# A change to a kernel

A Trainium2 kernel in raw Bass. Each change is traced through the code before it is run; then its result is given, and at the end why.

## The inputs

From the reference program:

~~~python
kernel_name = 'mk_macaron_d1_jaxref_r8_966a44'
_drawn_inputs = setup_inputs
def setup_inputs(seed: int=0):
    np.random.seed(seed)
    _w = jnp.asarray
    def _L0_attn_setup():
        import jax, jax.numpy as jnp
        import numpy as np
        HIDDEN = 256
        KEY_DIM = 256
        NUM_HEADS = 16
        EPS = 1e-05
        def rms_norm(x, w, eps=EPS):
            ms = jnp.mean(x * x, axis=-1, keepdims=True)
            return x * jax.lax.rsqrt(ms + eps) * w
        key = jax.random.key(seed)
        ks = jax.random.split(key, 6)
        bound = 1.0 / np.sqrt(HIDDEN)
        x = jax.random.normal(ks[0], (2, 256, HIDDEN), dtype=jnp.float32)
        rms_w = jnp.ones((HIDDEN,), dtype=jnp.float32)
        Wq = jax.random.uniform(ks[1], (HIDDEN, KEY_DIM), jnp.float32, -bound, bound)
        Wk = jax.random.uniform(ks[2], (HIDDEN, KEY_DIM), jnp.float32, -bound, bound)
        Wv = jax.random.uniform(ks[3], (HIDDEN, KEY_DIM), jnp.float32, -bound, bound)
        Wo = jax.random.uniform(ks[4], (KEY_DIM, HIDDEN), jnp.float32, -bound, bound)
        return {'x': x, 'rms_w': rms_w, 'Wq': Wq, 'Wk': Wk, 'Wv': Wv, 'Wo': Wo}
    _L0_attn_in = _L0_attn_setup()
    def _L0_ffn_setup():
        import jax, jax.numpy as jnp
        import numpy as np
        B, S, D, FF, E = (4, 256, 256, 1024, 2)
        key = jax.random.key(seed)
        k0, k1, k2, k3, k4 = jax.random.split(key, 5)
        s = 0.02
        return {'hidden_states': jax.random.normal(k0, (B, S, D), jnp.float32), 'gate_w': jax.random.normal(k1, (E, D), jnp.float32) * s, 'w_gate': jax.random.normal(k2, (E, FF, D), jnp.float32) * s, 'w_up': jax.random.normal(k3, (E, FF, D), jnp.float32) * s, 'w_down': jax.random.normal(k4, (E, D, FF), jnp.float32) * s}
    _L0_ffn_in = _L0_ffn_setup()
    _d = {'L0_attn_x': _L0_attn_in['x'], 'L0_attn_rms_w': _L0_attn_in['rms_w'], 'L0_attn_Wq': _L0_attn_in['Wq'], 'L0_attn_Wk': _L0_attn_in['Wk'], 'L0_attn_Wv': _L0_attn_in['Wv'], 'L0_attn_Wo': _L0_attn_in['Wo'], 'L0_ffn_gate_w': _L0_ffn_in['gate_w'], 'L0_ffn_w_gate': _L0_ffn_in['w_gate'], 'L0_ffn_w_up': _L0_ffn_in['w_up'], 'L0_ffn_w_down': _L0_ffn_in['w_down']}
    _x0 = _d['L0_attn_x']
    _d['L0_attn_x'] = jax.random.normal(jax.random.fold_in(jax.random.key(seed), 1), (8, 512, 256), dtype=_x0.dtype)
    del _x0
    return _d
def setup_inputs(seed=0):
    import zlib
    import numpy as np
    out = dict(_drawn_inputs(seed))
    spreads = {'L0_attn_rms_w': (1.0, 0.6)}
    factors = {'L0_attn_Wq': 8.0,
     'L0_attn_Wk': 8.0,
     'L0_attn_Wv': 2.836,
     'L0_attn_Wo': 2.777,
     'L0_ffn_gate_w': 5.196,
     'L0_ffn_w_gate': 3.817,
     'L0_ffn_w_up': 3.774,
     'L0_ffn_w_down': 3.773}
    for name, (base, spread) in spreads.items():
        noise = np.random.default_rng([zlib.crc32(name.encode()), seed]).standard_normal(out[name].shape)
        drawn = base * np.exp(spread * noise) if base else spread * noise
        out[name] = jnp.asarray(drawn.astype(out[name].dtype))
    for name, factor in factors.items():
        out[name] = (out[name] * factor).astype(out[name].dtype)
    return out
~~~

## The kernel

This version passes the check below. Parts that the changes do not touch are left out, as marked.

~~~python
from contextlib import ExitStack
import concourse.bass as bass
from concourse import mybir
F32 = mybir.dt.float32
F32R = mybir.dt.float32r
BF16 = mybir.dt.bfloat16
F16 = mybir.dt.float16
ALU = mybir.AluOpType
ACT = mybir.ActivationFunctionType
P = 128
B, S, D = 8, 512, 256
E, FF = 2, 1024
H = 16
HD = D // H
T = S // P
KB = D // P
FB = FF // P
UNITS = E * FB
EPS = 1e-5
QSCALE = -1.0 / 16.0
HUGE = 3e38
TWO_ONES = 1.0 + 0x3F80 / 2**23
QPART = [0, 1, 2, 0, 1, 0]
KPART = [0, 0, 0, 1, 1, 2]
ROWS = HD * len(QPART)
VW = 3 * HD + 1
FILLS = 3 * H
GROUPS = 2
HG = H // GROUPS
PER_SLOT = 5
WQ, WK, WV, WO = 0, D, 2 * D, 3 * D
PIECES = 3 * E + 1
STAGES = 4
S_FILLS = [[(3, 0)], [(2, 0), (0, 384)], [(1, 0)]]
ST_FILLS = [[(0, 0)], [(1, 0), (3, 384)], [(2, 0)]]
ST_WIDTH = [512, 512, 256]
DVE_LINKS = {"start": 8, "A0": 0, "A": 28, "B0": 14, "B": 14, "B7": 6}
POOL_LINKS = {"start": 5, "A0": 0, "A": 1, "B0": 6, "B": 6, "B7": 5}
def half_a(k, ffn, attend):
    extra = [[] for _ in range(UNITS)]
    fills = []
    if attend:
        for f in range(FILLS + 2):
            now = []
            if f < FILLS:
                now += [("scores_t", f), ("exp", f), ("causal", f)]
            if 1 <= f <= FILLS:
                now += [("p_split", f - 1)]
            if f >= 2:
                now += [("pv", f - 2)]
                if (f - 2) % (3 * HG) == 3 * HG - 1:
                    now += [("o_norm", (f - 2) // (3 * HG))]
            fills.append(now)
        extra[12] += [("transpose", "o")]
        extra[13] += [("out_proj", 0), ("out_proj", 1), ("stats", "second"), ("norm", "second")]
        extra[14] += [("transpose", "second"), ("route_a", "second")]
        extra[15] += [("route_b", "second")]
    if ffn and isinstance(k, int) and k == 0:
        for n, s in ((2, 0), (3, 2), (4, 3), (5, 5), (6, 6)):
            extra[s] += [("weights", n)]
    return steps("A", k, ffn, extra, fills, 1)
def half_b(k, ffn, project, ahead):
    extra = [[] for _ in range(UNITS)]
    fills = []
    if project:
        extra[0] += [("stats", "attn"), ("norm", "attn")]
        extra[1] += [("transpose", "attn")]
        extra[2] += [("proj", 0), ("proj", 1), ("proj_rest", 0), ("proj_rest", 1), ("qk_in", 0)]
        extra[3] += [("proj", 2), ("proj", 3), ("proj_rest", 2), ("proj_rest", 3), ("qk_in", 1)]
        extra[4] += [("proj", 4), ("proj", 5), ("proj_rest", 4), ("proj_rest", 5)]
        fills = [[("scores", f)] for f in range(FILLS)]
        if ahead:
            extra[8] += [("stats", "first"), ("norm", "first")]
            extra[9] += [("transpose", "first"), ("route_a", "first")]
            extra[10] += [("route_b", "first")]
        extra[15] += [("row_max", 0)]
    return steps("B", k, ffn, extra, fills, 5)
def steps(half, k, ffn, extra, fills, first):
    out = []
    fills = list(fills)
    pending = not (isinstance(k, int) and (half, k) in (("A", 0), ("A", 1), ("B", B)))
    for s in range(UNITS):
        def fill():
            if s >= first and fills:
                out.extend(fills.pop(0))
        down = s > 0 and ffn or s == 0 and pending
        for kb in range(KB):
            if ffn:
                out.append(("gate", s, kb))
            if kb == 0:
                fill()
        for kb in range(KB):
            if ffn:
                out.append(("up", s, kb))
            fill()
        for i in range(T):
            if down:
                out.append(("down", s - 1, i))
            if i % 2:
                fill()
        if down and s in (0, FB):
            out.append(("x_update", s - 1))
        out.extend(extra[s])
        if ffn:
            out.append(("h_split", s))
    while fills:
        out.extend(fills.pop(0))
    return out
class Round:
    def __init__(self, k):
        self.k = k
        self.fixed = isinstance(k, int)
        self.first = self.fixed and k == 0
        self.last = self.fixed and k == B
    def unit(self, half):
        if half == "A":
            return 0 if self.first else 32 * self.k - 16
        return 240 if self.last else 16 if self.first else 32 * self.k
    def batch(self, half):
        return self.k - 1 if half == "A" else self.k
    def transposed(self, what):
        if what == "first":
            return 2 if self.first else 4 * self.k + 2
        if what == "attn":
            return 1 if self.first else 4 * self.k + 1
        short = 1 if self.last else 0
        return 4 * self.k - 1 - short if what == "o" else 4 * self.k - short
    def normed(self, what):
        if what == "first":
            return 2 if self.first else 3 * self.k + 2
        if what == "attn":
            return 1 if self.first else 3 * self.k + 1
        return 3 * self.k - (1 if self.last else 0)
    def routed(self, what):
        if what == "first":
            return 1 if self.first else 2 * self.k + 1
        return 2 * self.k - (1 if self.last else 0)
class Start(Round):
    def __init__(self):
        Round.__init__(self, 0)
    def transposed(self, what):
        return 0
    def normed(self, what):
        return 0
    def routed(self, what):
        return 0
class Links:
    def __init__(self, eng, sem, per_part):
        self.eng, self.sem, self.per = eng, sem, per_part
        self.base, self.n, self.part = 0, 0, "start"
# ... lines 151 to 157 left out
        before = p["start"]
# ... lines 159 to 167 left out
def macaron(nc, x, rms_w, gate_w, w_gate, w_up, w_down, w_attn, out):
    with ExitStack() as ctx:
        def sb(name, shape, dt):
            return ctx.enter_context(nc.sbuf_tensor(name, shape, dt))
        def sem(name):
            return ctx.enter_context(nc.semaphore(name))
# ... lines 174 to 182 left out
        x_b = sb("x_b", [P, T, D], F32)
        x_c = sb("x_c", [P, T, D], F32)
# ... lines 185 to 191 left out
        qt = sb("qt", [P, H, S], BF16)
        kt = sb("kt", [P, H, S], BF16)
        v_parts = sb("v_parts", [P, T, H, VW], BF16)
        p_words, split_words, o_words = 2 * S, 3 * S, T * HG * VW
        area = sb("area", [P, p_words + split_words + o_words], F32)
        p_f32 = area[:, 0:p_words].rearrange("p (r n) -> p r n", r=2)
        p_f16 = area[:, p_words:p_words + split_words].bitcast(F16)
        p_hi = p_f16[:, 0:3 * S].rearrange("p (r n) -> p r n", r=3)
        p_lo = p_f16[:, 3 * S:6 * S].rearrange("p (r n) -> p r n", r=3)
        o_raw = area[:, p_words + split_words:].rearrange("p (i h c) -> p i h c", i=T, h=HG)
        xn = area[:, 0:T * D].rearrange("p (i d) -> p i d", i=T)
        rest = area[:, 0:2 * S].rearrange("p (r n) -> p r n", r=2)
        qk_parts = area[:, 2 * S:2 * S + 6 * S].bitcast(BF16).rearrange("p (c r n) -> p c r n", c=4, r=3)
        ident = sb("ident", [P, P], F32)
        mask = sb("mask", [P, S], BF16)
        w_diff = sb("w_diff", [P, 2, D], F32)
        rms_col = sb("rms_col", [P, KB], F32)
        minus_half = sb("minus_half", [P, T], F32)
        bn6 = sb("bn6", [P, T, 6], F32)
        mean_var = sb("mean_var", [P, T, 2], F32)
        rstd = sb("rstd", [P, T], F32)
        rms_scale = sb("rms_scale", [P, T], F32)
        tmp_pool = sb("tmp_pool", [P, T], F32)
        dlogit = sb("dlogit", [P, T], F32)
        neg_abs = sb("neg_abs", [P, T], F32)
        e_abs = sb("e_abs", [P, T], F32)
        prob = sb("prob", [P, T], F32)
        coef_a = sb("coef_a", [P, E, T], F32)
        coef_b = sb("coef_b", [P, E, T], F32)
        row_min = sb("row_min", [P, P], F32)
        max_parts = sb("max_parts", [P, 3, P], BF16)
        junk = w_diff[:, 1, :]
        recip = sb("recip", [P, T, HG], F32)
        ps_g = ctx.enter_context(nc.psum_tensor("ps_g", [P, S], F32))
        ps_u = ctx.enter_context(nc.psum_tensor("ps_u", [P, S], F32))
        ps_y = ctx.enter_context(nc.psum_tensor("ps_y", [P, T, D], F32))
        ps_t = ctx.enter_context(nc.psum_tensor("ps_t", [P, KB, S], F32))
        ps_r = ctx.enter_context(nc.psum_tensor("ps_r", [P, 2, S], F32))
        ps_o = ps_t[:, 1, 0:T * VW]
        ps_m = ps_t[:, 0, 0:P]
        qk_scratch = nc.dram_tensor("qk_scratch", [4, 3, HG, HD, S], BF16, kind="Internal").ap()
        max_scratch = nc.dram_tensor("max_scratch", [3, T, H, P], BF16, kind="Internal").ap()
        w_in = [sem(f"w_in{n}") for n in range(PIECES)]
        small_in, x_in, x_out = sem("small_in"), sem("x_in"), sem("x_out")
        qk_saved, max_saved, max_in = sem("qk_saved"), sem("max_saved"), sem("max_in")
        qk_loaded = [sem(f"qk_loaded{g}") for g in range(GROUPS)]
        const_ready, ones_ready, diff_ready = sem("const_ready"), sem("ones_ready"), sem("diff_ready")
        w_hi_done, w_ready = sem("w_hi_done"), sem("w_ready")
        stats_done, rstd_done, xn_ready = sem("stats_done"), sem("rstd_done"), sem("xn_ready")
# ... lines 241 to 246 left out
        proj_done, part1_done, rest_done, part2_done, part3_done = (
            sem("proj_done"), sem("part1_done"), sem("rest_done"), sem("part2_done"), sem("part3_done"))
# ... lines 249 to 251 left out
        p_hi_done, p_lo_done, pv_done = sem("p_hi_done"), sem("p_lo_done"), sem("pv_done")
        o_copied, o_normed, wo_done, x_c_ready = sem("o_copied"), sem("o_normed"), sem("wo_done"), sem("x_c_ready")
# ... lines 254 to 262 left out
        def flat(ap):
            return ap.rearrange("p a b -> p (a b)")
        def xt_of(what):
            return (xt_a_hi, xt_a_lo) if what in ("first", "attn") else (xt_b_hi, xt_b_lo)
        def source(what):
            return {"first": x_a, "attn": x_b, "second": x_c}[what]
        def diag(ap):
            return ap.rearrange("p (a b) -> p a b", b=P)[:, 0:4:3, :]
# ... lines 271 to 303 left out
        def met(eng):
            eng.sem_inc(met_waits[eng], 1)
        def down_unit(half, r, s):
            base = r.unit("B") if half == "end" else r.unit(half)
            return base + s, s % UNITS
        @block.sync
        def _(sp):
            def batch_view(ap, n):
                return ap[bass.ds(n, 1)].rearrange("o (i p) d -> p (o i) d", p=P)
            sp.dma_start(x_a[:], batch_view(x, 0)).then_inc(x_in, 16)
            sp.dma_start(w_diff[:], gate_w.partition_broadcast(P)).then_inc(small_in, 16)
            sp.dma_start(rms_col[:], rms_w).then_inc(small_in, 16)
            for n in range(PIECES):
                if n >= STAGES:
                    sp.wait_ge(w_ready, n - STAGES + 1)
                sp.dma_start(stage[n % STAGES], flat(raw[n])).then_inc(w_in[n], 16)
            def emit(half, r, st):
                a = r.batch(half) if half != "end" else None
                if st[0] == "x_update":
                    u, s = down_unit(half, r, st[1])
                    if s != UNITS - 1:
                        return
                    if half == "B":
                        if not (r.last or r.fixed and r.k == B - 1):
                            sp.wait_ge(x_updated, 2 * pass_of(r, "A") + 2)
                            met(sp)
                            sp.dma_start(x_a[:], batch_view(x, r.k + 1)).then_inc(x_in, 16)
                    else:
                        done = 15 if half == "end" else None
                        n = B - 1 if half == "end" else r.k - 2
                        if half == "end":
                            sp.wait_ge(x_updated, 2 * (done + 1))
                        else:
                            sp.wait_ge(x_updated, 2 * (2 * r.k - 2) + 2)
                            met(sp)
                        sp.dma_start(batch_view(out, n), x_c[:]).then_inc(x_out, 16)
                elif st[0] == "proj_rest" and st[1] < 4:
                    c = st[1]
                    sp.wait_ge(part3_done, 6 * a + c + 1)
                    sp.dma_start(qk_scratch[c].rearrange("r h d t -> (h d) r t"),
                                 qk_parts[:, c]).then_inc(qk_saved, 16)
                elif st[0] == "qk_in":
                    g = st[1]
                    sp.wait_ge(qk_saved, 16 * (4 * a + 2 * g + 2))
                    met(sp)
                    if g == 0:
                        if r.first:
                            sp.wait_ge(w_ready, PIECES)
                        else:
                            sp.wait_ge(st_done, FILLS * a)
                    for n in range(len(QPART)):
                        rows = slice(HD * n, HD * n + HD)
                        heads = slice(HG * g, HG * g + HG)
                        sp.dma_start(qt[rows, heads, :], qk_scratch[2 * g, QPART[n]].rearrange(
                            "h d t -> d h t")).then_inc(qk_loaded[g], 16)
                        sp.dma_start(kt[rows, heads, :], qk_scratch[2 * g + 1, KPART[n]].rearrange(
                            "h d t -> d h t")).then_inc(qk_loaded[g], 16)
                elif st[0] == "row_max":
                    sp.wait_ge(max_parts_done, a + 1)
                    sp.dma_start(max_scratch.rearrange("r i h s -> (i h) r s"),
                                 max_parts[0:T * H]).then_inc(max_saved, 16)
                    sp.wait_ge(max_saved, 16 * (a + 1))
                    for n in range(3):
                        sp.dma_start(qt[ROWS + n:ROWS + n + 1].rearrange("o h (i s) -> o h i s", i=T),
                                     max_scratch[n:n + 1].rearrange("o i h s -> o h i s")
                                     ).then_inc(max_in, 16)
# ... lines 370 to 372 left out
        def _(pool):
            link = Links(pool, pool_link, POOL_LINKS)
            link(pool.memset(ident[:], 0.0))
            link(pool.affine_select(out=ident[:], in_=ident[:], compare_op=ALU.not_equal, fill=1.0,
                                    base=0, pattern=[[-1, P]], channel_multiplier=1))
            link(pool.memset(mask[:], 0.0))
            link(pool.affine_select(out=mask[:, S - P:S], in_=mask[:, S - P:S], compare_op=ALU.is_ge,
                                    fill=HUGE, base=0, pattern=[[-1, P]], channel_multiplier=1))
            pool.memset(minus_half[:], -0.5)
            pool.memset(v_parts[:], 1.0)
            pool.memset(row_min[:], 0.0).then_inc(const_ready, 1)
            pool.wait_ge(const_ready, 1)
            def emit(half, r, st):
                if st[0] == "stats":
                    n = r.normed(st[1])
                    pool.wait_ge(stats_done, n + 1)
                    met(pool)
                    var = mean_var[:, :, 1]
                    link(pool.tensor_scalar(tmp_pool[:], var, EPS, None, ALU.add))
                    ins = pool.tensor_tensor(rstd[:], tmp_pool[:], minus_half[:], ALU.pow)
                    if st[1] == "attn":
                        link(ins)
                        link(pool.tensor_tensor(tmp_pool[:], rstd[:], rstd[:], ALU.mult))
                        link(pool.tensor_tensor(tmp_pool[:], tmp_pool[:], var, ALU.mult))
                        met(pool)
                        link(pool.tensor_scalar(tmp_pool[:], tmp_pool[:], EPS, None, ALU.add))
                        ins = pool.tensor_tensor(rms_scale[:], tmp_pool[:], minus_half[:], ALU.pow)
                    ins.then_inc(rstd_done, 1)
                elif st[0] == "weights" and st[1] == PIECES - 1:
                    pool.wait_ge(w_ready, PIECES)
                    pool.wait_ge(h_lo_done, 12)
                    pool.memset(kt[ROWS:ROWS + 3].bitcast(F32), TWO_ONES).then_inc(ones_ready, 1)
                    pool.wait_ge(ones_ready, 1)
                elif st[0] == "h_split":
                    u = r.unit(half) + st[1]
                    pool.wait_ge(h_hi_done, u + 1)
                    for c in (slice(0, S // 2), slice(S // 2, S)):
                        pool.tensor_tensor(h_lo[:, c], hid[:, st[1] % 2, c], h_hi[:, c].bitcast(F32),
                                           ALU.subtract).then_inc(h_lo_done, 1)
                elif st[0] == "causal":
                    f = st[1]
                    pool.wait_ge(exp_done, FILLS * r.batch(half) + f + 1)
                    met(pool)
                    p = p_f32[:, f % 2, :]
                    p = diag(p) if f % 3 == 1 else p[:, 0:P]
                    pool.affine_select(out=p, in_=p, compare_op=ALU.is_ge, fill=0.0, base=0,
                                       pattern=[[0, 2], [1, P]] if f % 3 == 1 else [[1, P]],
                                       channel_multiplier=-1).then_inc(causal_done, 1)
            for st in start_stages:
                emit("start", Start(), st)
            run(pool, emit, link.enter)
        @block.scalar
        def _(act):
            def emit(half, r, st):
                what = st[0]
                if what == "weights":
                    n = st[1]
                    act.wait_ge(w_in[n], 16)
                    act.activation(flat(split[n][0]), stage[n % STAGES], ACT.Copy).then_inc(w_hi_done, 1)
                elif what == "transpose":
                    n = r.transposed(st[1])
                    if half == "start" or r.first and st[1] == "attn":
                        act.wait_ge(small_in, 32)
                    for kb in range(KB):
                        act.wait_ge(t_done, 2 * n + kb + 1)
                        scale = rms_col[:, kb:kb + 1] if st[1] == "attn" else 1.0
                        act.activation(xt_of(st[1])[0][:, kb, :], ps_t[:, kb, :], ACT.Copy,
# ... lines 440 to 464 left out
                elif what == "proj_rest":
# ... lines 466 to 469 left out
                    else:
                        act.activation(v_parts[:, 2 * (c - 4):2 * (c - 4) + 2, :, HD:2 * HD],
                                       rest[:, c % 2, :].rearrange("p (i h d) -> p i h d", i=2, h=H),
                                       ACT.Copy).then_inc(part2_done, 1)
                elif what == "exp":
                    a, f = r.batch(half), st[1]
                    act.wait_ge(st_done, FILLS * a + f + 1)
                    if f >= 2 or not (r.fixed and r.k == 1):
                        act.wait_ge(p_lo_done, FILLS * a + f - 1)
                    n = ST_WIDTH[f % 3]
                    act.activation(p_f32[:, f % 2, 0:n], ps_r[:, f % 2, 0:n], ACT.Exp,
                                   scale=-1.0).then_inc(exp_done, 1)
                elif what == "p_split" and st[1] % 3:
                    a, f = r.batch(half), st[1]
                    act.wait_ge(causal_done, FILLS * a + f + 1)
                    if f >= 3 or not (r.fixed and r.k == 1):
                        act.wait_ge(pv_done, FILLS * a + f - 2)
                    n = ST_WIDTH[f % 3]
                    act.activation(p_hi[:, f % 3, 0:n], p_f32[:, f % 2, 0:n], ACT.Copy).then_inc(p_hi_done, 1)
                elif what == "pv" and st[1] % 3 == 2:
                    a, h = r.batch(half), st[1] // 3
                    act.wait_ge(pv_done, FILLS * a + 3 * h + 3)
                    if h % HG == 0:
                        act.wait_ge(o_normed, 2 * a + h // HG)
                    act.activation(o_raw[:, :, h % HG, :], ps_o.rearrange("p (i c) -> p i c", i=T),
                                   ACT.Copy).then_inc(o_copied, 1)
            for st in start_stages:
                emit("start", Start(), st)
            run(act, emit)
        @block.vector
        def _(dve):
            link = Links(dve, dve_link, DVE_LINKS)
            dve.wait_ge(small_in, 32)
            dve.tensor_tensor(w_diff[:, 0, :], w_diff[:, 0, :], w_diff[:, 1, :],
                              ALU.subtract).then_inc(diff_ready, 1)
            dve.wait_ge(diff_ready, 1)
            def emit(half, r, st):
                what = st[0]
# ... lines 508 to 512 left out
                elif what == "stats":
# ... lines 514 to 524 left out
                    for i in range(T):
                        ins = dve.bn_aggr(mean_var[:, i, :], bn6[:, i, :])
                    ins.then_inc(stats_done, 1)
                elif what == "norm":
                    src = source(st[1])
                    dve.wait_ge(stats_done, r.normed(st[1]) + 1)
                    dve.wait_ge(rstd_done, r.normed(st[1]) + 1)
                    if st[1] == "second":
                        dve.wait_ge(p_lo_done, FILLS * (r.batch(half) + 1))
                    elif st[1] == "first" and half == "B":
                        dve.wait_ge(part3_done, 6 * r.batch(half) + 6)
                    for i in range(T):
                        ins = dve.tensor_scalar(xn[:, i, :], src[:, i, :], mean_var[:, i, 0:1],
                                                rstd[:, i:i + 1], ALU.subtract, ALU.mult)
                    if st[1] == "attn":
                        link(ins)
                        link(dve.tensor_tensor(flat(x_b[:]), flat(x_b[:]), flat(xn), ALU.add))
                        for i in range(T):
                            ins = dve.tensor_scalar(xn[:, i, :], xn[:, i, :], rms_scale[:, i:i + 1], None,
                                                    ALU.mult)
                    ins.then_inc(xn_ready, 1)
                elif what == "transpose":
                    n = r.transposed(st[1])
                    hi, lo = xt_of(st[1])
# ... lines 549 to 558 left out
                elif what == "route_a":
                    dve.wait_ge(xn_ready, r.normed(st[1]) + 1)
                    for i in range(T):
                        link(dve.tensor_tensor_reduce(junk, xn[:, i, :], w_diff[:, 0, :], 1.0, 0.0,
                                                      ALU.mult, ALU.add, dlogit[:, i:i + 1]))
                    dve.scalar_tensor_tensor(out=neg_abs[:], in0=dlogit[:], scalar=-1.0, in1=dlogit[:],
                                             op0=ALU.mult, op1=ALU.min).then_inc(dlogit_done, 1)
                elif what == "route_b":
                    coef = coef_a if st[1] == "first" else coef_b
# ... lines 568 to 642 left out
                elif what == "row_max":
                    a = r.batch(half)
                    m = ps_m[0:T * H]
                    parts, left = max_parts[0:T * H], w_diff[0:T * H, 1, 0:P]
                    dve.wait_ge(mt_done, a + 1)
                    link(dve.tensor_scalar(parts[:, 0, :], m, -1.0, None, ALU.mult))
                    link(dve.scalar_tensor_tensor(out=left, in0=m, scalar=-1.0, in1=parts[:, 0, :],
# ... lines 650 to 653 left out
                elif what == "p_split":
                    a, f = r.batch(half), st[1]
                    n = ST_WIDTH[f % 3]
                    if f % 3:
                        dve.wait_ge(p_hi_done, 2 * H * a + 2 * (f // 3) + f % 3)
                    else:
                        dve.wait_ge(causal_done, FILLS * a + f + 1)
                        if f or not (r.fixed and r.k == 1):
                            dve.wait_ge(pv_done, FILLS * a + f - 2)
                        link(dve.tensor_copy(p_hi[:, 0, 0:n], p_f32[:, f % 2, 0:n]))
                    dve.tensor_tensor(p_lo[:, f % 3, 0:n], p_f32[:, f % 2, 0:n], p_hi[:, f % 3, 0:n],
                                      ALU.subtract).then_inc(p_lo_done, 1)
                elif what == "o_norm":
                    a, g = r.batch(half), st[1]
                    dve.wait_ge(o_copied, H * a + HG * (g + 1))
                    if g == 0 and not (r.fixed and r.k == 1):
                        dve.wait_ge(x_out, 16 * a)
                    o = x_c[:, :, HD * HG * g:HD * HG * (g + 1)].rearrange("p i (h d) -> p i h d", h=HG)
                    dve.tensor_tensor(o, o_raw[:, :, :, 0:HD], o_raw[:, :, :, HD:2 * HD], ALU.add)
                    link(dve.reciprocal(recip[:], o_raw[:, :, :, 3 * HD]))
                    link(dve.tensor_tensor(o, o, o_raw[:, :, :, 2 * HD:3 * HD], ALU.add))
                    dve.tensor_tensor(o, o, recip[:].unsqueeze(3).to_broadcast([P, T, HG, HD]),
                                      ALU.mult).then_inc(o_normed, 1)
                elif what == "out_proj":
                    a, g = r.batch(half), st[1]
# ... lines 679 to 691 left out
        def _(pe):
# ... lines 693 to 700 left out
            def emit(half, r, st):
                what = st[0]
                if what == "transpose":
                    n = r.transposed(st[1])
                    if st[1] == "o":
                        pe.wait_ge(o_normed, 2 * r.batch(half) + 2)
                        src = x_c
                    else:
                        pe.wait_ge(xn_ready, r.normed(st[1]) + 1)
                        src = xn
                    if half == "start":
# ... lines 712 to 819 left out
                elif what == "pv":
# ... lines 821 to 827 left out
                    for j, at in ST_FILLS[f % 3]:
                        for i in range(j, T):
                            for p in (p_hi, p_lo):
                                ins = pe.matmul(ps_o[:, i * VW:(i + 1) * VW],
                                                p[:, f % 3, at + (i - j) * P:at + (i - j + 1) * P],
                                                v_parts[:, j, h, :],
                                                start=(f % 3 == 0 and i == 0 and p is p_hi),
                                                stop=(f % 3 == 2), skip_group_check=True)
                    ins.then_inc(pv_done, 1)
                elif what == "out_proj":
                    a, g = r.batch(half), st[1]
# ... lines 839 to 852 left out
def kernel(L0_attn_x, L0_attn_rms_w, L0_attn_Wq, L0_attn_Wk, L0_attn_Wv, L0_attn_Wo, L0_ffn_gate_w,
# ... lines 854 to 861 left out
    attn = np.concatenate([np.asarray(w) for w in (L0_attn_Wq, L0_attn_Wk, L0_attn_Wv, L0_attn_Wo)], axis=1)
# ... lines 863 to 872 left out
    args = [nc.dram_tensor(n, a.shape, mybir.dt.from_np(a.dtype), kind="ExternalInput").ap()
            for n, a in arrays.items()]
    args.append(nc.dram_tensor("out", (B, S, D), F32, kind="ExternalOutput").ap())
# ... lines 876 to 879 left out
~~~

## The check

Each version is built for the chip and then run in the instruction-level simulator with its race detector on. The run must end, and the outputs must be finite and agree with the reference within bounds. A version can fail by a data race, a semaphore race, a deadlock, NaN or inf, wrong values, a read of memory that it has not written, or a refusal by the build. The simulator fills memory that was never written with NaN and refuses most reads of bytes that still belong to an earlier tile.

## Change 1, to the kernel above

~~~diff
--- before.py
+++ after.py
@@ -27,84 +27,93 @@
 FILLS = 3 * H
 GROUPS = 2
 HG = H // GROUPS
-PER_SLOT = 5
+OG = 4
 WQ, WK, WV, WO = 0, D, 2 * D, 3 * D
 PIECES = 3 * E + 1
 STAGES = 4
 S_FILLS = [[(3, 0)], [(2, 0), (0, 384)], [(1, 0)]]
 ST_FILLS = [[(0, 0)], [(1, 0), (3, 384)], [(2, 0)]]
 ST_WIDTH = [512, 512, 256]
-DVE_LINKS = {"start": 8, "A0": 0, "A": 28, "B0": 14, "B": 14, "B7": 6}
-POOL_LINKS = {"start": 5, "A0": 0, "A": 1, "B0": 6, "B": 6, "B7": 5}
+DVE_LINKS = {"start": 8, "A0": 0, "A": 32, "B0": 13, "B": 13, "B7": 5}
+POOL_LINKS = {"start": 7, "A0": 0, "A": 3, "B0": 13, "B": 13, "B7": 10}
 def half_a(k, ffn, attend):
-    extra = [[] for _ in range(UNITS)]
-    fills = []
+    plan = {}
     if attend:
-        for f in range(FILLS + 2):
+        fills = []
+        for f in range(FILLS + 3):
             now = []
             if f < FILLS:
                 now += [("scores_t", f), ("exp", f), ("causal", f)]
-            if 1 <= f <= FILLS:
-                now += [("p_split", f - 1)]
-            if f >= 2:
-                now += [("pv", f - 2)]
-                if (f - 2) % (3 * HG) == 3 * HG - 1:
-                    now += [("o_norm", (f - 2) // (3 * HG))]
+            if 2 <= f < FILLS + 2:
+                now += [("p_split", f - 2)]
+            if f >= 3:
+                now += [("pv", f - 3)]
+                if (f - 3) % (3 * OG) == 3 * OG - 1:
+                    now += [("o_norm", (f - 3) // (3 * OG))]
             fills.append(now)
-        extra[12] += [("transpose", "o")]
-        extra[13] += [("out_proj", 0), ("out_proj", 1), ("stats", "second"), ("norm", "second")]
-        extra[14] += [("transpose", "second"), ("route_a", "second")]
-        extra[15] += [("route_b", "second")]
+        place(plan, A_SCORES, fills)
+        put(plan, (12, 3), ("transpose", "o"))
+        put(plan, (12, 4), ("out_proj", 0), ("out_proj", 1), ("stats", "second"))
+        put(plan, (13, 4), ("norm", "second"))
+        put(plan, (14, 2), ("transpose", "second"), ("route_a", "second"))
+        put(plan, (15, 2), ("route_b", "second"))
     if ffn and isinstance(k, int) and k == 0:
         for n, s in ((2, 0), (3, 2), (4, 3), (5, 5), (6, 6)):
-            extra[s] += [("weights", n)]
-    return steps("A", k, ffn, extra, fills, 1)
+            put(plan, (s, 4), ("weights", n))
+    return steps("A", k, ffn, plan)
 def half_b(k, ffn, project, ahead):
-    extra = [[] for _ in range(UNITS)]
-    fills = []
+    plan = {}
     if project:
-        extra[0] += [("stats", "attn"), ("norm", "attn")]
-        extra[1] += [("transpose", "attn")]
-        extra[2] += [("proj", 0), ("proj", 1), ("proj_rest", 0), ("proj_rest", 1), ("qk_in", 0)]
-        extra[3] += [("proj", 2), ("proj", 3), ("proj_rest", 2), ("proj_rest", 3), ("qk_in", 1)]
-        extra[4] += [("proj", 4), ("proj", 5), ("proj_rest", 4), ("proj_rest", 5)]
-        fills = [[("scores", f)] for f in range(FILLS)]
+        put(plan, (0, 4), ("stats", "attn"))
+        put(plan, (1, 2), ("norm", "attn"))
+        put(plan, (1, 4), ("transpose", "attn"))
+        proj = [[] for _ in range(8)]
+        for c in range(6):
+            proj[c].append(("proj", c))
+            proj[c + 1].append(("proj_rest", c))
+        proj[3].append(("qk_in", 0))
+        proj[5].append(("qk_in", 1))
+        place(plan, B_PROJ, proj)
         if ahead:
-            extra[8] += [("stats", "first"), ("norm", "first")]
-            extra[9] += [("transpose", "first"), ("route_a", "first")]
-            extra[10] += [("route_b", "first")]
-        extra[15] += [("row_max", 0)]
-    return steps("B", k, ffn, extra, fills, 5)
-def steps(half, k, ffn, extra, fills, first):
+            put(plan, (3, 0), ("stats", "first"))
+            put(plan, (4, 1), ("norm", "first"))
+            put(plan, (4, 4), ("transpose", "first"), ("route_a", "first"))
+            put(plan, (5, 1), ("route_b", "first"))
+        place(plan, B_SCORES, [[("scores", f)] for f in range(FILLS)])
+        put(plan, (15, 4), ("row_max", 0))
+    return steps("B", k, ffn, plan)
+A_SCORES, B_PROJ, B_SCORES = (1, 0), (2, 0), (5, 1)
+POINTS = 5
+def put(plan, where, *stages):
+    plan.setdefault(where, []).extend(stages)
+def place(plan, start, groups):
+    at = start[0] * POINTS + start[1]
+    for n, group in enumerate(groups):
+        where = min(at + n, UNITS * POINTS - 1)
+        put(plan, (where // POINTS, where % POINTS), *group)
+def steps(half, k, ffn, plan):
     out = []
-    fills = list(fills)
     pending = not (isinstance(k, int) and (half, k) in (("A", 0), ("A", 1), ("B", B)))
     for s in range(UNITS):
-        def fill():
-            if s >= first and fills:
-                out.extend(fills.pop(0))
-        down = s > 0 and ffn or s == 0 and pending
+        down = ffn if s else pending
         for kb in range(KB):
             if ffn:
                 out.append(("gate", s, kb))
             if kb == 0:
-                fill()
+                out.extend(plan.get((s, 0), []))
         for kb in range(KB):
             if ffn:
                 out.append(("up", s, kb))
-            fill()
+            out.extend(plan.get((s, 1 + kb), []))
         for i in range(T):
             if down:
                 out.append(("down", s - 1, i))
             if i % 2:
-                fill()
-        if down and s in (0, FB):
-            out.append(("x_update", s - 1))
-        out.extend(extra[s])
+                if down and i == T - 1 and s in (0, FB):
+                    out.append(("x_update", s - 1))
+                out.extend(plan.get((s, 3 + i // 2), []))
         if ffn:
             out.append(("h_split", s))
-    while fills:
-        out.extend(fills.pop(0))
     return out
 class Round:
     def __init__(self, k):
@@ -192,25 +201,31 @@
         qt = sb("qt", [P, H, S], BF16)
         kt = sb("kt", [P, H, S], BF16)
         v_parts = sb("v_parts", [P, T, H, VW], BF16)
-        p_words, split_words, o_words = 2 * S, 3 * S, T * HG * VW
+        p_words, split_words, o_words = 3 * S, 4 * S, T * OG * VW
         area = sb("area", [P, p_words + split_words + o_words], F32)
-        p_f32 = area[:, 0:p_words].rearrange("p (r n) -> p r n", r=2)
+        p_f32 = area[:, 0:p_words].rearrange("p (r n) -> p r n", r=3)
         p_f16 = area[:, p_words:p_words + split_words].bitcast(F16)
-        p_hi = p_f16[:, 0:3 * S].rearrange("p (r n) -> p r n", r=3)
-        p_lo = p_f16[:, 3 * S:6 * S].rearrange("p (r n) -> p r n", r=3)
-        o_raw = area[:, p_words + split_words:].rearrange("p (i h c) -> p i h c", i=T, h=HG)
+        p_hi = p_f16[:, 0:4 * S].rearrange("p (r n) -> p r n", r=4)
+        p_lo = p_f16[:, 4 * S:8 * S].rearrange("p (r n) -> p r n", r=4)
+        o_raw = area[:, p_words + split_words:].rearrange("p (i h c) -> p i h c", i=T, h=OG)
         xn = area[:, 0:T * D].rearrange("p (i d) -> p i d", i=T)
         rest = area[:, 0:2 * S].rearrange("p (r n) -> p r n", r=2)
+        max_parts = area[:, 0:3 * P // 2].bitcast(BF16).rearrange("p (r n) -> p r n", r=3)
+        max_rest = area[:, 2 * P:3 * P]
         qk_parts = area[:, 2 * S:2 * S + 6 * S].bitcast(BF16).rearrange("p (c r n) -> p c r n", c=4, r=3)
         ident = sb("ident", [P, P], F32)
         mask = sb("mask", [P, S], BF16)
-        w_diff = sb("w_diff", [P, 2, D], F32)
+        w_diff = sb("w_diff", [P, D], F32)
         rms_col = sb("rms_col", [P, KB], F32)
         minus_half = sb("minus_half", [P, T], F32)
         bn6 = sb("bn6", [P, T, 6], F32)
         mean_var = sb("mean_var", [P, T, 2], F32)
         rstd = sb("rstd", [P, T], F32)
+        shift = sb("shift", [P, T], F32)
         rms_scale = sb("rms_scale", [P, T], F32)
+        attn_scale = sb("attn_scale", [P, T], F32)
+        attn_shift = sb("attn_shift", [P, T], F32)
+        res_scale = sb("res_scale", [P, T], F32)
         tmp_pool = sb("tmp_pool", [P, T], F32)
         dlogit = sb("dlogit", [P, T], F32)
         neg_abs = sb("neg_abs", [P, T], F32)
@@ -219,9 +234,8 @@
         coef_a = sb("coef_a", [P, E, T], F32)
         coef_b = sb("coef_b", [P, E, T], F32)
         row_min = sb("row_min", [P, P], F32)
-        max_parts = sb("max_parts", [P, 3, P], BF16)
-        junk = w_diff[:, 1, :]
-        recip = sb("recip", [P, T, HG], F32)
+        junk = sb("junk", [P, D], BF16)
+        recip = sb("recip", [P, T, OG], F32)
         ps_g = ctx.enter_context(nc.psum_tensor("ps_g", [P, S], F32))
         ps_u = ctx.enter_context(nc.psum_tensor("ps_u", [P, S], F32))
         ps_y = ctx.enter_context(nc.psum_tensor("ps_y", [P, T, D], F32))
@@ -311,7 +325,7 @@
             def batch_view(ap, n):
                 return ap[bass.ds(n, 1)].rearrange("o (i p) d -> p (o i) d", p=P)
             sp.dma_start(x_a[:], batch_view(x, 0)).then_inc(x_in, 16)
-            sp.dma_start(w_diff[:], gate_w.partition_broadcast(P)).then_inc(small_in, 16)
+            sp.dma_start(x_c[:, 0:E, :], gate_w.partition_broadcast(P)).then_inc(small_in, 16)
             sp.dma_start(rms_col[:], rms_w).then_inc(small_in, 16)
             for n in range(PIECES):
                 if n >= STAGES:
@@ -389,14 +403,21 @@
                     met(pool)
                     var = mean_var[:, :, 1]
                     link(pool.tensor_scalar(tmp_pool[:], var, EPS, None, ALU.add))
-                    ins = pool.tensor_tensor(rstd[:], tmp_pool[:], minus_half[:], ALU.pow)
+                    link(pool.tensor_tensor(rstd[:], tmp_pool[:], minus_half[:], ALU.pow))
+                    met(pool)
+                    link(pool.tensor_scalar(tmp_pool[:], mean_var[:, :, 0], -1.0, None, ALU.mult))
+                    ins = pool.tensor_tensor(shift[:], tmp_pool[:], rstd[:], ALU.mult)
                     if st[1] == "attn":
                         link(ins)
                         link(pool.tensor_tensor(tmp_pool[:], rstd[:], rstd[:], ALU.mult))
                         link(pool.tensor_tensor(tmp_pool[:], tmp_pool[:], var, ALU.mult))
                         met(pool)
                         link(pool.tensor_scalar(tmp_pool[:], tmp_pool[:], EPS, None, ALU.add))
-                        ins = pool.tensor_tensor(rms_scale[:], tmp_pool[:], minus_half[:], ALU.pow)
+                        link(pool.tensor_tensor(rms_scale[:], tmp_pool[:], minus_half[:], ALU.pow))
+                        link(pool.tensor_tensor(attn_scale[:], rstd[:], rms_scale[:], ALU.mult))
+                        link(pool.tensor_tensor(attn_shift[:], shift[:], rms_scale[:], ALU.mult))
+                        met(pool)
+                        ins = pool.tensor_scalar(res_scale[:], rstd[:], 1.0, None, ALU.add)
                     ins.then_inc(rstd_done, 1)
                 elif st[0] == "weights" and st[1] == PIECES - 1:
                     pool.wait_ge(w_ready, PIECES)
@@ -413,7 +434,7 @@
                     f = st[1]
                     pool.wait_ge(exp_done, FILLS * r.batch(half) + f + 1)
                     met(pool)
-                    p = p_f32[:, f % 2, :]
+                    p = p_f32[:, f % 3, :]
                     p = diag(p) if f % 3 == 1 else p[:, 0:P]
                     pool.affine_select(out=p, in_=p, compare_op=ALU.is_ge, fill=0.0, base=0,
                                        pattern=[[0, 2], [1, P]] if f % 3 == 1 else [[1, P]],
@@ -429,6 +450,18 @@
                     n = st[1]
                     act.wait_ge(w_in[n], 16)
                     act.activation(flat(split[n][0]), stage[n % STAGES], ACT.Copy).then_inc(w_hi_done, 1)
+                elif what == "norm":
+                    n = r.normed(st[1])
+                    act.wait_ge(rstd_done, n + 1)
+                    if st[1] == "second":
+                        act.wait_ge(p_lo_done, FILLS * (r.batch(half) + 1))
+                    elif st[1] == "first" and half == "B":
+                        act.wait_ge(part3_done, 6 * r.batch(half) + 6)
+                    scale, bias = (attn_scale, attn_shift) if st[1] == "attn" else (rstd, shift)
+                    for i in range(T):
+                        ins = act.activation(xn[:, i, :], source(st[1])[:, i, :], ACT.Identity,
+                                             bias=bias[:, i:i + 1], scale=scale[:, i:i + 1])
+                    ins.then_inc(xn_ready, 1)
                 elif what == "transpose":
                     n = r.transposed(st[1])
                     if half == "start" or r.first and st[1] == "attn":
@@ -474,24 +507,24 @@
                 elif what == "exp":
                     a, f = r.batch(half), st[1]
                     act.wait_ge(st_done, FILLS * a + f + 1)
-                    if f >= 2 or not (r.fixed and r.k == 1):
-                        act.wait_ge(p_lo_done, FILLS * a + f - 1)
+                    if f >= 3 or not (r.fixed and r.k == 1):
+                        act.wait_ge(p_lo_done, FILLS * a + f - 2)
                     n = ST_WIDTH[f % 3]
-                    act.activation(p_f32[:, f % 2, 0:n], ps_r[:, f % 2, 0:n], ACT.Exp,
+                    act.activation(p_f32[:, f % 3, 0:n], ps_r[:, f % 2, 0:n], ACT.Exp,
                                    scale=-1.0).then_inc(exp_done, 1)
                 elif what == "p_split" and st[1] % 3:
                     a, f = r.batch(half), st[1]
                     act.wait_ge(causal_done, FILLS * a + f + 1)
-                    if f >= 3 or not (r.fixed and r.k == 1):
-                        act.wait_ge(pv_done, FILLS * a + f - 2)
+                    if f >= 4 or not (r.fixed and r.k == 1):
+                        act.wait_ge(pv_done, FILLS * a + f - 3)
                     n = ST_WIDTH[f % 3]
-                    act.activation(p_hi[:, f % 3, 0:n], p_f32[:, f % 2, 0:n], ACT.Copy).then_inc(p_hi_done, 1)
+                    act.activation(p_hi[:, f % 4, 0:n], p_f32[:, f % 3, 0:n], ACT.Copy).then_inc(p_hi_done, 1)
                 elif what == "pv" and st[1] % 3 == 2:
                     a, h = r.batch(half), st[1] // 3
                     act.wait_ge(pv_done, FILLS * a + 3 * h + 3)
-                    if h % HG == 0:
-                        act.wait_ge(o_normed, 2 * a + h // HG)
-                    act.activation(o_raw[:, :, h % HG, :], ps_o.rearrange("p (i c) -> p i c", i=T),
+                    if h % OG == 0:
+                        act.wait_ge(o_normed, H // OG * a + h // OG)
+                    act.activation(o_raw[:, :, h % OG, :], ps_o.rearrange("p (i c) -> p i c", i=T),
                                    ACT.Copy).then_inc(o_copied, 1)
             for st in start_stages:
                 emit("start", Start(), st)
@@ -500,8 +533,7 @@
         def _(dve):
             link = Links(dve, dve_link, DVE_LINKS)
             dve.wait_ge(small_in, 32)
-            dve.tensor_tensor(w_diff[:, 0, :], w_diff[:, 0, :], w_diff[:, 1, :],
-                              ALU.subtract).then_inc(diff_ready, 1)
+            dve.tensor_tensor(w_diff[:], x_c[:, 0, :], x_c[:, 1, :], ALU.subtract).then_inc(diff_ready, 1)
             dve.wait_ge(diff_ready, 1)
             def emit(half, r, st):
                 what = st[0]
@@ -525,24 +557,12 @@
                     for i in range(T):
                         ins = dve.bn_aggr(mean_var[:, i, :], bn6[:, i, :])
                     ins.then_inc(stats_done, 1)
-                elif what == "norm":
-                    src = source(st[1])
-                    dve.wait_ge(stats_done, r.normed(st[1]) + 1)
-                    dve.wait_ge(rstd_done, r.normed(st[1]) + 1)
-                    if st[1] == "second":
-                        dve.wait_ge(p_lo_done, FILLS * (r.batch(half) + 1))
-                    elif st[1] == "first" and half == "B":
-                        dve.wait_ge(part3_done, 6 * r.batch(half) + 6)
+                elif what == "norm" and st[1] == "attn":
+                    dve.wait_ge(xn_ready, r.normed(st[1]) + 1)
                     for i in range(T):
-                        ins = dve.tensor_scalar(xn[:, i, :], src[:, i, :], mean_var[:, i, 0:1],
-                                                rstd[:, i:i + 1], ALU.subtract, ALU.mult)
-                    if st[1] == "attn":
-                        link(ins)
-                        link(dve.tensor_tensor(flat(x_b[:]), flat(x_b[:]), flat(xn), ALU.add))
-                        for i in range(T):
-                            ins = dve.tensor_scalar(xn[:, i, :], xn[:, i, :], rms_scale[:, i:i + 1], None,
-                                                    ALU.mult)
-                    ins.then_inc(xn_ready, 1)
+                        ins = dve.tensor_scalar(x_b[:, i, :], x_b[:, i, :], res_scale[:, i:i + 1],
+                                                shift[:, i:i + 1], ALU.mult, ALU.add)
+                    link(ins)
                 elif what == "transpose":
                     n = r.transposed(st[1])
                     hi, lo = xt_of(st[1])
@@ -559,7 +579,7 @@
                 elif what == "route_a":
                     dve.wait_ge(xn_ready, r.normed(st[1]) + 1)
                     for i in range(T):
-                        link(dve.tensor_tensor_reduce(junk, xn[:, i, :], w_diff[:, 0, :], 1.0, 0.0,
+                        link(dve.tensor_tensor_reduce(junk[:], xn[:, i, :], w_diff[:], 1.0, 0.0,
                                                       ALU.mult, ALU.add, dlogit[:, i:i + 1]))
                     dve.scalar_tensor_tensor(out=neg_abs[:], in0=dlogit[:], scalar=-1.0, in1=dlogit[:],
                                              op0=ALU.mult, op1=ALU.min).then_inc(dlogit_done, 1)
@@ -643,7 +663,7 @@
                 elif what == "row_max":
                     a = r.batch(half)
                     m = ps_m[0:T * H]
-                    parts, left = max_parts[0:T * H], w_diff[0:T * H, 1, 0:P]
+                    parts, left = max_parts[0:T * H], max_rest[0:T * H]
                     dve.wait_ge(mt_done, a + 1)
                     link(dve.tensor_scalar(parts[:, 0, :], m, -1.0, None, ALU.mult))
                     link(dve.scalar_tensor_tensor(out=left, in0=m, scalar=-1.0, in1=parts[:, 0, :],
@@ -658,21 +678,21 @@
                         dve.wait_ge(p_hi_done, 2 * H * a + 2 * (f // 3) + f % 3)
                     else:
                         dve.wait_ge(causal_done, FILLS * a + f + 1)
-                        if f or not (r.fixed and r.k == 1):
-                            dve.wait_ge(pv_done, FILLS * a + f - 2)
-                        link(dve.tensor_copy(p_hi[:, 0, 0:n], p_f32[:, f % 2, 0:n]))
-                    dve.tensor_tensor(p_lo[:, f % 3, 0:n], p_f32[:, f % 2, 0:n], p_hi[:, f % 3, 0:n],
+                        if f >= 4 or not (r.fixed and r.k == 1):
+                            dve.wait_ge(pv_done, FILLS * a + f - 3)
+                        link(dve.tensor_copy(p_hi[:, f % 4, 0:n], p_f32[:, f % 3, 0:n]))
+                    dve.tensor_tensor(p_lo[:, f % 4, 0:n], p_f32[:, f % 3, 0:n], p_hi[:, f % 4, 0:n],
                                       ALU.subtract).then_inc(p_lo_done, 1)
                 elif what == "o_norm":
                     a, g = r.batch(half), st[1]
-                    dve.wait_ge(o_copied, H * a + HG * (g + 1))
+                    dve.wait_ge(o_copied, H * a + OG * (g + 1))
                     if g == 0 and not (r.fixed and r.k == 1):
                         dve.wait_ge(x_out, 16 * a)
-                    o = x_c[:, :, HD * HG * g:HD * HG * (g + 1)].rearrange("p i (h d) -> p i h d", h=HG)
+                    o = x_c[:, :, HD * OG * g:HD * OG * (g + 1)].rearrange("p i (h d) -> p i h d", h=OG)
                     dve.tensor_tensor(o, o_raw[:, :, :, 0:HD], o_raw[:, :, :, HD:2 * HD], ALU.add)
                     link(dve.reciprocal(recip[:], o_raw[:, :, :, 3 * HD]))
                     link(dve.tensor_tensor(o, o, o_raw[:, :, :, 2 * HD:3 * HD], ALU.add))
-                    dve.tensor_tensor(o, o, recip[:].unsqueeze(3).to_broadcast([P, T, HG, HD]),
+                    dve.tensor_tensor(o, o, recip[:].unsqueeze(3).to_broadcast([P, T, OG, HD]),
                                       ALU.mult).then_inc(o_normed, 1)
                 elif what == "out_proj":
                     a, g = r.batch(half), st[1]
@@ -703,7 +723,7 @@
                 if what == "transpose":
                     n = r.transposed(st[1])
                     if st[1] == "o":
-                        pe.wait_ge(o_normed, 2 * r.batch(half) + 2)
+                        pe.wait_ge(o_normed, H // OG * (r.batch(half) + 1))
                         src = x_c
                     else:
                         pe.wait_ge(xn_ready, r.normed(st[1]) + 1)
@@ -829,7 +849,7 @@
                         for i in range(j, T):
                             for p in (p_hi, p_lo):
                                 ins = pe.matmul(ps_o[:, i * VW:(i + 1) * VW],
-                                                p[:, f % 3, at + (i - j) * P:at + (i - j + 1) * P],
+                                                p[:, f % 4, at + (i - j) * P:at + (i - j + 1) * P],
                                                 v_parts[:, j, h, :],
                                                 start=(f % 3 == 0 and i == 0 and p is p_hi),
                                                 stop=(f % 3 == 2), skip_group_check=True)
~~~

### Trace

1. The hunks, in order.
 - Constants: `PER_SLOT` goes, `OG = 4` arrives, and the link tables for DVE and Pool change.
 - `half_a`, `half_b`, `put`, `place`, `steps`: stages are placed at (unit, point). The A pipeline becomes one fill deeper, proj and proj_rest are interleaved, and `qk_in` moves.
 - Buffers: `area` gets three `p_f32` slots, four `p_hi`/`p_lo` slots and a 4-head `o_raw`. `max_parts` and `max_rest` move into `area`. `shift`, `attn_scale`, `attn_shift`, `res_scale` and `junk` are new.
 - Sync: gate_w lands in `x_c[:, 0:E, :]`.
 - Pool: stats produces shift and scales, and `causal` uses f % 3.
 - ACT: it now does `norm`. exp, p_split and pv indices and waits change.
 - DVE: `norm` keeps only the x_b update, and route_a, row_max, p_split and o_norm are re-indexed.
 - PE: the `o_normed` count and the f % 4 slot change.

2. Does the removal of `PER_SLOT` leave a use? No printed line uses it, and the left-out lines cannot be read, so nothing is concluded.

3. Pool link counts. The start has 4 setup links plus stats "first" with add, pow and negate = 3, total 7. A: 3. Attn: 3, then shift, square, times var, plus EPS, rms_scale, attn_scale, attn_shift = 10. B is 10 + 3 = 13 and B7 is 10. All match `POOL_LINKS`.

4. DVE link counts. `o_norm` has 2 links and now runs 4 times instead of 2, so 28 + 4 = 32. Attn norm drops from 2 links to 1, so 14 becomes 13 and 6 becomes 5. They match.

5. Are the new area layouts in bounds? `area` is 1536 + 2048 + 4·4·49 = 4368 words. `qk_parts` ends at 1024 + 3072 = 4096. `max_parts` takes words 0..191 and `max_rest` words 256..383, which are disjoint. The growth is small.

6. Softmax slots. Exp f writes slot f % 3 after `p_lo_done` reaches FILLS·a + f − 2, so fills up to f−3 are split. For f = 3 the count is 1 and slot 0 is free. For f = 47 the count is 45, covering fill 44, slot 2. p_split f waits for `pv_done` f − 3, so pv of f−4 is finished. For f = 4 the count is 1, and slot 0 is free. 48 divides by 3 and by 4, so batches join cleanly.

7. Can that order deadlock? Group f issues exp f, then p_split f−2, then pv f−3. Exp f needs p_split f−3, issued in group f−1. p_split f−2 needs pv f−6, issued in group f−3. Nothing printed waits forward.

8. The `o_raw` ring. ACT at h = 4 waits for `o_normed` 4a + 1. o_norm 0 follows pv 11 and waits for `o_copied` 16a + 4, while the h = 4 copy comes with pv 14. h = 0 waits for 4a. PE waits for 4(a + 1) before the o transpose. The counts agree.

9. ACT norm writes xn where DVE once did. Could DVE's route_a of the earlier norm still be reading it? The write needs `rstd_done` n + 1, which needs `stats_done` n + 1, whose DVE instruction follows route_a in the strict FIFO. PE's reads are behind the t_done waits of ACT itself. Identity with [P, 1] scale and bias is an ordinary ACTIVATE. x_b is rewritten by DVE only after `xn_ready`. The algebra x·(1 + rstd) + shift equals x + xn.

10. gate_w in `x_c`: DVE waits for `small_in` 32, the sum of both DMAs, before reading x_c. The first o_norm write is later on DVE. This closes.

11. `max_parts` under `p_f32[0]`: DVE writes it after `mt_done`. Sync saves it and waits for `max_saved` before the `max_in` DMAs. Exp waits for `st_done`; the PE wait on `max_in` is in left-out lines, so that link is not shown.

12. Now the projection order. The loop does `proj[c].append(("proj", c))` and `proj[c + 1].append(("proj_rest", c))`, and afterwards `proj[3].append(("qk_in", 0))`. By hand:
 - group 0: proj 0
 - group 1: proj_rest 0, proj 1
 - group 2: proj_rest 1, proj 2
 - group 3: proj_rest 2, proj 3, qk_in 0
 - group 4: proj_rest 3, proj 4
 - group 5: proj_rest 4, proj 5, qk_in 1
 - group 6: proj_rest 5

13. What does sync issue from that list? For proj_rest c < 4 it waits for `part3_done` 6a + c + 1 and starts a DMA `.then_inc(qk_saved, 16)`. For qk_in g it does `sp.wait_ge(qk_saved, 16 * (4 * a + 2 * g + 2))`. With a = 0 the stream is save 0, save 1, save 2, then wait for `qk_saved` ≥ 32.

14. Is 32 still proof that saves 0 and 1 landed? Three DMAs that add 48 in total may be in flight. In the code before, the list was proj_rest 0, 1, qk_in 0, then 2, 3, qk_in 1, so 32 was everything issued. Now save 2 can supply up to 16 of the 32 while some engines of save 1 have not posted. The Trainium skill's DMA page states that completion is not FIFO per issuing engine, and that two DMAs in flight sharing one semaphore let a wait pass before the earlier one has fully landed.

15. Does some other line order save 2 behind save 1? Between them sync waits only for `part3_done` 3, which counts the production of parts by compute engines, not the landing of DMAs. No printed wait on `qk_saved` stands between save 0 and the qk_in 0 wait. The HBM reads from `qk_scratch[0]` and `[1]` then rest on this wait alone. The same happens for every a, at 16·(4a + 2).

16. qk_in 1 in group 5: all four saves are issued and the wait is for 16·(4a + 4), the full total. That one is sound.

17. Remaining places: stats "first" at (3, 0) comes after attn norm at (1, 2), where DVE waited for `xn_ready`, so `mean_var`, `shift` and `rstd` are free. x_update is emitted before the (0, 4) stats. `coef_a` is rewritten at (5, 1), after B's unit 0 update. No second fault shows.

18. Weighing: slot rings, link tables and buffer overlays hold where printed. The misplaced `qk_in` 0 leaves a wait that increments of save 1 or save 2 can meet, from the first round on, in program order rather than by timing luck. The reads of `qk_scratch` that follow would also be unordered, but the wait is met first. The forecast is a semaphore race on `qk_saved`.

Verdict before the run: it fails with a semaphore race (chance of passing: 7 in 100).

### Result

The version failed with a semaphore race.

~~~text
SemaphoreRace: SP (I-75) waits for semaphore $110 qk_saved >= 32, which can be met by SP (I-69) (incremented it to 16), SP (I-71) (incremented it to 32) and also by SP (I-71) (incremented it to 32), SP (I-73) (incremented it to 48): on hardware the wait may pass after either.
~~~

## Trying a fix

Step 14 found it: SP's wait for `qk_saved` >= 32 counts I-69 and I-71, saves 0 and 1, but I-73, save 2, can fill it. The repair puts `("qk_in", 0)` after save 1 and before save 2, in group 2. Step 16 clears `qk_in` 1.

~~~diff
--- before.py
+++ after.py
@@ -72,5 +72,5 @@
             proj[c].append(("proj", c))
             proj[c + 1].append(("proj_rest", c))
-        proj[3].append(("qk_in", 0))
+        proj[2].append(("qk_in", 0))
         proj[5].append(("qk_in", 1))
         place(plan, B_PROJ, proj)
~~~

Sync now issues saves 0 and 1, waits for 32, and only then issues save 2, so the later increment is ordered after the wait. The same holds for each a, because `qk_in` 1 waits for the full earlier total. No count or buffer size changes, and the stage's other waits name work issued earlier. The remaining risk is a second fault in the new overlays or in left-out waits that this message hid. Chance of passing: 77 in 100.

The patched version passed the check.

The run confirms that the race on `qk_saved` is gone and that no other fault shows in this check; the patched version was not run on a chip. The patch cures the fault. It gives up a part of the planned order: save 2 can no longer start while save 0 or 1 is in flight. Putting `("qk_in", 0)` first in group 3, ahead of `("proj_rest", 2)`, would give the same order of saves and wait.

## Why change 1 failed

The deciding rule is on the DMA page of the Trainium skill: completion is not FIFO per issuing engine, and with two DMAs in flight on one semaphore a wait can pass before the earlier one has landed.

Before the change, `qk_in` 0 stood ahead of `proj_rest` 2, so the awaited value was everything issued by then.

A chip would be harmed too. The loads into `qt` and `kt` could read `qk_scratch[0]` or `[1]` before its save has landed, since no other printed wait covers those saves.

The trace in hindsight. The forecast was right. Steps 13 to 15 decided it and hold; step 15 matters most, because `part3_done` counts production, not landing. Step 16 also holds, and the patched version relies on it: it leaves `qk_in` 1 in group 5.

Step 11 left the `max_in` link open on left-out lines, and step 2 the use of `PER_SLOT`. The patch touches neither, and the passing run settles both for this check. The trace named no second fault, and none showed.

To carry over. When a change moves a wait on a shared DMA semaphore past a further DMA that increments it, check that each increment which the awaited value does not count is ordered after the wait, or after the increments that the value counts.
